# A change to a kernel

A Trainium2 kernel in raw Bass. Each change is traced through the code before it is run; then its result is given, and at the end why.

## The inputs

From the reference program:

~~~python
kernel_name = 'mk_decoder_preln_d2_seqx_r8_137bc7'
~~~

The reference program's inputs, by name, type and shape:

~~~text
x: float32 [2, 256, 128]
ctx_768: float32 [2, 512, 96]
L0_attn_mask: bool [256, 256]
L0_attn_Wq: float32 [128, 128]
L0_attn_Wk: float32 [128, 128]
L0_attn_Wv: float32 [128, 128]
L0_attn_Wout: float32 [128, 128]
L0_xattn_Wq: float32 [128, 512]
L0_xattn_Wk: float32 [96, 512]
L0_xattn_Wv: float32 [96, 512]
L0_xattn_Wout: float32 [512, 128]
L0_xattn_bout: float32 [128]
L0_ffn_g_info: float32 [12, 2, 128]
L0_ffn_W_qkv: float32 [128, 384]
L0_ffn_W_proj: float32 [128, 128]
L0_ffn_b_proj: float32 [128]
L1_attn_Wq: float32 [128, 128]
L1_attn_Wk: float32 [128, 128]
L1_attn_Wv: float32 [128, 128]
L1_attn_Wbeta: float32 [128, 16]
L1_attn_Wg: float32 [128, 128]
L1_attn_Wout: float32 [128, 128]
L1_attn_ln_g: float32 [128]
L1_attn_ln_b: float32 [128]
L1_xattn_Wq: float32 [128, 1024]
L1_xattn_Wk: float32 [96, 1024]
L1_xattn_Wv: float32 [96, 1024]
L1_xattn_Wo: float32 [1024, 128]
L1_xattn_bo: float32 [128]
L1_ffn_W_fc: float32 [512, 128]
L1_ffn_ln_w: float32 [512]
L1_ffn_ln_b: float32 [512]
L1_ffn_W_proj: float32 [128, 512]
~~~

## The kernel

This version passes the check below. Parts that the changes do not touch are left out, as marked.

~~~python
from contextlib import ExitStack
import numpy as np
import concourse.bass as bass
from concourse import mybir
ALU = mybir.AluOpType
ACT = mybir.ActivationFunctionType
AX = mybir.AxisListType.X
AXY = mybir.AxisListType.XY
F32 = mybir.dt.float32
F16 = mybir.dt.float16
P = 128
B = 2
S = 256
T = B * S
NT = T // P
D = 128
SC = 512
DC = 96
NC_T = B * SC // P
REG = 5
H16 = 16
LN_EPS = 1e-5
LN_EXP = "natural_log_exp_and_others"
BIG = 32768.0
C_ID, C_BLK, C_BIAS = 0, 128, 132
NCF = C_BIAS + 4
R_SEL, R_POS, R_NEG = 0, 8 * 128, 9 * 128
NCH = 10 * 128
def constants():
# ... lines 30 to 36 left out
    for j in range(8):
        half[:, R_SEL + j * P:R_SEL + (j + 1) * P] = p[:, None] == (p[None, :] // 8) * 8 + j
    half[0, R_POS:R_POS + P] = p % 32 == 25
    half[0, R_NEG:R_NEG + P] = p % 32 == 26
    return c, half
class Phase:
    def __init__(self, name, heads, dh, layer):
        self.name, self.heads, self.dh, self.layer = name, heads, dh, layer
        self.small = dh == 8
        self.U = heads // (4 if self.small else 2)
        self.scale = dh ** -0.5
PHASES = {ph.name: ph for ph in (
    Phase("attn0", 16, 8, 0), Phase("cross0", 8, 64, 1), Phase("mixer", 16, 8, 2), Phase("cross1", 16, 64, 4))}
def job(kind, ph="", b=0, u=0, i=0):
    return kind, ph, b, u, i
def prepare(name, b, p):
    return job("prep" if PHASES[name].small else "Q", name, b, p)
WITHIN = ("S", "turn", "M", "PV", "dT", "den", "div", "norm", "put", "mask", "prep", "Q")
def attentions(*parts):
    units = [(name, b, u, k0) for name, b, k0 in parts for u in range(PHASES[name].U)]
    steps = {s: [] for s in range(-10, 2 * len(units) + 2)}
    for k, (name, b, u, start) in enumerate(units):
        def put(step, late, kind, i=0):
            steps[max(step, start + late + 2 * u, -10)].append(job(kind, name, b, u, i))
        never = -100
        if PHASES[name].small:
            if u % 2 == 0:
                steps[max(2 * k - 9, start + u, -10)].append(job("prep", name, b, u // 2))
            put(2 * k - 7, 1, "mask")
            put(2 * k - 5, 2, "M", 0)
            put(2 * k - 4, 3, "M", 1)
            put(2 * k - 3, 4, "turn")
        else:
            if u % 2 == 0:
                steps[max(2 * k - 6, start + u, -10)].append(job("Q", name, b, u // 2))
            put(2 * k - 5, 1, "M", 0)
            put(2 * k - 4, 2, "M", 1)
            put(2 * k - 3, 3, "turn")
        for i in range(2):
            put(2 * k + i, never, "S", i)
        if PHASES[name].small:
            for kind, step in (("PV", 2), ("dT", 3), ("div", 3)):
                put(2 * k + step, never, kind)
        else:
            for kind, step, i in (("PV", 1, 0), ("PV", 2, 1), ("den", 3, 0), ("norm", 3, 0)):
                put(2 * k + step, never, kind, i)
    for s, js in steps.items():
        js.sort(key=lambda j: WITHIN.index(j[0]))
        n = sum(WITHIN.index(j[0]) < WITHIN.index("put") for j in js)
        steps[s] = (js[:n], [], js[n:])
    return steps
def place_in(steps, jobs):
    for s, js in jobs.items():
        steps[s][1].extend(js)
def line(steps):
    return [j for s in sorted(steps) for part in steps[s] for j in part]
def norm_jobs(n, b):
    return [job("ln", "", b, n), job("ln2", "", b, n), job("xt", "", b, n)]
def small_tail(name, b):
    return [job("zT", name, b), job("out", name, b)]
def cross_tail(name, b):
    return [job("out", name, b)]
def mixer_front(b):
    return norm_jobs(2, b) + [job("qt", "mixer", b), job("kq", "mixer", b), job("sim", "mixer", b),
                              job("simT", "mixer", b), job("vs", "mixer", b)]
def registers(b):
    return [job(k, "mixer", b) for k in ("qx", "rs", "rt", "rv")]
def delta(b):
    return norm_jobs(3, b) + [job(k, "", b) for k in ("dp", "dg", "dn", "dt")] + \
        [job("sp", "", b, m) for m in range(4)] + [job(k, "", b) for k in ("oT", "dl", "dl2", "yT", "dout")]
def feed(b):
    return norm_jobs(5, b) + [job(k, "", b) for k in ("ff1", "fl", "fl2", "fT", "ff2")]
def schedule():
    a0, x0, f0, y1 = "attn0", "cross0", "mixer", "cross1"
    K0, K1 = ([job("K", n, 0, u) for u in range(PHASES[n].U)] for n in (x0, y1))
    V0, V1 = [job("V", x0, 0, i) for i in range(4)], [job("V", y1, 0, i) for i in range(8)]
    def norm(n, b):
        return [[j] for j in norm_jobs(n, b)]
    one = attentions((a0, 0, -9), (a0, 1, -3), (x0, 0, 12), (x0, 1, 20))
    (ln, ln2, xt), (ln_, ln2_, xt_) = norm(0, 0), norm(0, 1)
    head = ln + ln_ + ln2 + xt + [job("kq", a0, 0)]
    place_in(one, {-8: ln2_, -7: xt_, -4: [job("kq", a0, 1)], -2: [job("vs", a0, 0)], -1: [job("vs", a0, 1)], 0: [job("ctx")]})
    (ln, ln2, xt), (ln_, ln2_, xt_) = norm(1, 0), norm(1, 1)
    (mln, mln2, mxt) = norm(2, 0)
    zT, out = small_tail(a0, 0)
    zT_, out_ = small_tail(a0, 1)
    mix = mixer_front(0)[3:]
    place_in(one, {
        3: [K0[0]], 6: [K0[1]], 8: [K0[2]],
        9: [zT, V0[0]], 10: [out] + ln + [V0[1]], 11: ln2 + [V0[2]] + xt, 12: [K0[3]],
        17: [zT_], 18: [out_] + ln_, 19: ln2_ + [V0[3]] + xt_,
        25: cross_tail(x0, 0) + mln, 26: mln2, 27: mxt, 28: mix[:2], 29: mix[2:3], 31: mix[3:]})
    (ln, ln2, xt) = norm(2, 1)
    qt, kq, sim, simT, vs = mixer_front(1)[3:]
    classes = cross_tail(x0, 1) + ln + V1[0:2] + ln2 + xt + [qt, sim, kq, V1[2], simT, vs, job("cls", f0)] + V1[3:5]
    two = attentions((f0, 0, -9), (f0, 1, -4))
    qx, rs, rt, rv = registers(0)
    qx_, rs_, rt_, rv_ = registers(1)
    (ln, ln2, xt), (ln_, ln2_, xt_), (ln4, ln24, xt4) = norm(3, 0), norm(3, 1), norm(4, 0)
    zT, out = small_tail(f0, 0)
    zT_, out_ = small_tail(f0, 1)
    dp, dg, dn, dt, s0, s1, s2, s3, oT, dl, dl2, yT, dout = delta(0)[3:]
    place_in(two, {
        -9: [V1[5]], -6: K1[0:1], -4: K1[1:2], -2: K1[2:3], -1: K1[3:4],
        1: [qx], 3: [rs], 7: [rt], 9: [rv, zT], 10: [out, qx_] + ln, 11: ln2 + [rs_], 12: xt, 13: [dp], 14: [dg, dn, rt_],
        16: [dt], 17: [s0]})
    ends = [rv_, zT_, s1, K1[4], s2, out_] + ln_ + [V1[6], s3, K1[5], oT, dl] + ln2_ + xt_ + [dl2, K1[6], yT, V1[7], dout] \
        + ln4 + [K1[7]] + ln24 + xt4
    three = attentions((y1, 0, -9), (y1, 1, 11))
    dp, dg, dn, dt, s0, s1, s2, s3, oT, dl, dl2, yT, dout = delta(1)[3:]
    (ln, ln2, xt), (ln_, ln2_, xt_) = norm(4, 1), norm(5, 0)
    ff1, fl, fl2, fT, ff2 = feed(0)[3:]
    tern = [job("tern", i=i) for i in range(2)]
    place_in(three, {
        -6: [dp], -4: [dg, dn], -2: [dt], -1: [s0], 0: [s1], 1: [s2], 2: [s3], 4: [oT], 5: [dl], 6: [dl2],
        7: [yT], 8: [dout] + ln, 9: ln2, 10: xt,
        13: [job("gsum")], 14: [job("tg")], 15: tern[:1], 16: [job("tt")], 18: cross_tail(y1, 0) + ln_, 19: ln2_, 20: xt_,
        21: tern[1:], 22: [job("tt", i=1)], 23: [ff1], 24: [job("bt"), fl], 25: [fl2], 26: [fT], 28: [ff2]})
    return head + line(one) + classes + line(two) + ends + line(three) + cross_tail(y1, 1) + feed(1)
INPUTS = {
    "x": (B, S, D), "ctx": (B, SC, DC),
    "a_Wq": (D, D), "a_Wk": (D, D), "a_Wv": (D, D), "a_Wo": (D, D),
    "c0_Wq": (D, 512), "c0_Wk": (DC, 512), "c0_Wv": (DC, 512), "c0_Wo": (512, D), "c0_bo": (D,),
    "m_g": (12, 2, D), "m_Wqkv": (D, 3 * D), "m_Wo": (D, D), "m_bo": (D,),
    "d_Wq": (D, D), "d_Wk": (D, D), "d_Wv": (D, D), "d_Wbeta": (D, H16), "d_Wg": (D, D), "d_Wo": (D, D),
    "d_lng": (D,), "d_lnb": (D,),
    "c1_Wq": (D, 1024), "c1_Wk": (DC, 1024), "c1_Wv": (DC, 1024), "c1_Wo": (1024, D), "c1_bo": (D,),
    "f_Wfc": (512, D), "f_lnw": (512,), "f_lnb": (512,), "f_Wpj": (D, 512),
}
def decoder(nc, g, cf, ch, out):
    plan = schedule()
    BANKS = {k: n for n, ks in ((2, ("prep", "M", "S", "ctx", "K", "V", "dp", "dt", "sp", "ff1", "fT")),
                                (1, ("xt", "kq", "vs", "turn", "Q", "zT", "out", "qt", "simT", "qx", "rs", "rt", "rv", "dg", "oT",
                                     "yT", "dout", "ff2", "tg", "tt", "bt", "dT"))) for k in ks}
    nth, place, seen, banks, until = {}, {}, {}, {}, {}
    at, count_of, holder = 0, [0] * 6, [None] * 6
    for j in plan:
        seen[j[0]] = seen.get(j[0], 0) + 1
        nth[j] = seen[j[0]]
        n = 1 if j[0] == "PV" and PHASES[j[1]].small else BANKS.get(j[0], 0)
        if n:
            if at + n > 6:
# ... lines 179 to 185 left out
    for kind, name, b, u, i in plan:
# ... lines 187 to 196 left out
    def count(kind, ph="", b=0, u=0, i=0):
        return nth[kind, ph, b, u, i]
    with ExitStack() as ctx:
        def sb(name, shape, dt=F32):
            return ctx.enter_context(nc.sbuf_tensor(name, shape, dt))
        sems = {}
        def sem(name):
            if name not in sems:
                sems[name] = ctx.enter_context(nc.semaphore(name))
            return sems[name]
# ... lines 207 to 220 left out
        spread = sb("spread", [P, 1024])
        spread_k, spread_q = ({part: spread[:, (2 * x + k) * 256:(2 * x + k + 1) * 256].bitcast(F16)
                               for k, part in enumerate("hl")} for x in range(2))
        wo2 = {"cross0": sb("wo_c0", [P, 4, D]), "cross1": spread[:].rearrange("p (u n) -> p u n", u=8)}
        brow = {n: sb("brow_" + n, [1, D]) for n in ("cross0", "mixer", "cross1", "feed")}
# ... lines 226 to 228 left out
        qg, qgsq = sb("qg", [P, D]), sb("qgsq", [P, D])
        x = sb("x", [P, NT, D])
        xn = sb("xn", [P, NT, D])
        xnT = sb("xnT", [P, T])
        stats = sb("stats", [P, NT, 6])
        mv = sb("mv", [P, 8, NT, 2])
        rstd, rt1, rt2 = sb("rstd", [P, 8, NT]), sb("rt1", [P, 8, NT]), sb("rt2", [P, 8, NT])
        ctxT = sb("ctxT", [DC, NC_T * P])
        V = sb("V", [P, NC_T, 1024])
        Khl_a = sb("Khl_a", [P, 2, 4, B * SC], F16)
        Qhl = sb("Qhl", [P, 3, 2, T], F16)
        Pc = sb("Pc", [P, 4, 1024])
        Psum = sb("Psum", [P, 2, 512])
        Zs = sb("Zs", [P, 2, 512])
        mxw = sb("mxw", [P, 2, 2, P])
        negm = sb("negm", [P, 2, S], F16)
        one_row = sb("one_row", [P, P], F16)
        small_kv = sb("small_kv", [P, 4096])
        V8 = small_kv[:, 0:2048].rearrange("p (t h c) -> p t h c", t=NT, h=16)
        KQ = small_kv[:, 2048:4096].bitcast(F16).rearrange("p (x u t) -> p x u t", x=2, u=4)
        Khl_b = small_kv[:].bitcast(F16).rearrange("p (x u t) -> p x u t", x=2, u=4)
        Qm = sb("Qm", [P, 4, 4, S], F16)
        mx8 = sb("mx8", [P, 2, 2, 4])
        mrow = sb("mrow", [4, 2, S], F16)
        Ps = sb("Ps", [P, 4, 1024])
        zn_late = Ps[:].rearrange("p a (u t) -> p (a u) t", u=2)
        mid = sb("mid", [P, 2048])
        hl16 = mid[:, 0:1024].bitcast(F16).rearrange("p (b x t) -> p b x t", b=B, x=2)
        Zc = sb("Zc", [P, 2, S])
        zt = sb("zt", [P, NT, 16, 8])
        zTb = zt[:].rearrange("p (b t) h d -> p b (t h d)", b=B)
        rd8 = sb("rd8", [P, 2, 2, 4])
        gn, n2 = sb("gn", [P, 3, H16]), sb("n2", [P, B, 3, 2 * H16])
        dot, sim = sb("dot", [P, B, 2 * H16]), sb("sim", [P, NT])
        simrow = zTb[0:1, :, :]
        ext = sb("ext", [1, 4])
        cls_q, cls_k = (Psum[0:1, k, :].bitcast(F16).rearrange("p (c b s) -> p c b s", c=2, b=B) for k in range(2))
        qx = sb("qx", [P, B, 4, REG], F16)
        Qx = sb("Qx", [P, B, 4, 32], F16)
        mreg = sb("mreg", [P, B, 3])
        Preg = mid[:, 1024:1536].rearrange("p (b s) -> p b s", b=B)
        PregT = mid[:, 1536:2048].rearrange("p (b k q) -> p b k q", b=B, k=2)
        scratch = sb("scratch", [P, 5120])
        def room(a, n):
            return scratch[:, a:a + n]
# ... lines 274 to 302 left out
        fcT, pjT = mid[:, 1536:1792].bitcast(F16), mid[:, 1792:2048].bitcast(F16)
        def keys(name, part, u):
            return (Khl_a if u < 4 else Khl_b)[:, part, u % 4, :]
        PS = ctx.enter_context(nc.psum_tensor("PS", [P, 6, 512], F32))
        ACC = ctx.enter_context(nc.psum_tensor("ACC", [P, 2, 512], F32))
        def slot(j):
            return PS[:, banks[j][0]:banks[j][0] + banks[j][2], :]
        def freed(j):
            return sem(f"bank_free{banks[j][0]}")
        def after(engine, kind, name="", b=0, u=0, i=0):
            first, n, _ = banks[kind, name, b, u, i]
            engine.wait_ge(sem(f"bank_free{first}"), n)
        def tiles(b):
            return range(2 * b, 2 * b + 2)
        def cols(b):
            return slice(b * S, (b + 1) * S)
        def tok(r):
            return r.rearrange("p (t d) -> p t d", t=2)
# ... lines 321 to 325 left out
            def load(dst, src, name):
                sp.dma_start(dst, src).then_inc(sem(name), 16)
            def bcast(v):
                return v.unsqueeze(0).to_broadcast([P, v.shape[0]])
            def row(v):
                return v.unsqueeze(0)
# ... lines 332 to 385 left out
        def _(pool):
            v = nc.gpsimd
            done = {}
            def alone(ins, name):
                done[name] = done.get(name, 0) + 1
                ins.then_inc(sem(name), 1)
                pool.wait_ge(sem(name), done[name])
# ... lines 393 to 423 left out
            for j in plan:
# ... lines 425 to 427 left out
                elif kind == "dg":
# ... lines 429 to 435 left out
                    for k, w in enumerate((lng, lnb)):
                        v.tensor_tensor(tok(d_gate_w[k]), tok(d_gate[2]),
                                        w[:].unsqueeze(1).to_broadcast([P, 2, D]), ALU.mult).then_inc(sem("gates_set"), 1)
                elif kind == "sp":
                    n = nth[j]
# ... lines 441 to 460 left out
        def _(pe):
            mm, transpose = nc.tensor.matmul, nc.tensor.transpose
            def take(j):
                for first, n in until[j]:
                    pe.wait_ge(sem(f"bank_free{first}"), n)
                return slot(j)
            def turn_tokens(dst, src):
                for t in range(2):
                    last = transpose(dst[:, t * P:(t + 1) * P], src(t), ident)
                return last
            def by_token(dst, w, b, width=P):
                for k, t in enumerate(tiles(b)):
                    last = mm(dst[:, k * width:(k + 1) * width], xnT[:, t * P:(t + 1) * P], w, start=True, stop=True)
                return last
            def maxima(j):
                kind, name, b, u, i = j
                small = PHASES[name].small
                if i == 0:
                    if small:
                        pe.wait_ge(sem("masked"), 4 * count("mask", name, b, u))
                    else:
                        after(pe, "Q", name, b, u // 2)
# ... lines 483 to 496 left out
            def scores(j):
# ... lines 498 to 505 left out
                        last = mm(dst[:, k, :], KQ[:, 0, u, b * S + k * P:b * S + (k + 1) * P],
                                  Qm[:, c % 4, 2 * i:2 * i + 2, :], start=True, stop=True)
                else:
                    q = Qhl[:, qbuf[name, b, u // 2], :, (u % 2) * S:(u % 2 + 1) * S]
                    for k in range(2):
                        kt = slice(b * SC + (2 * i + k) * P, b * SC + (2 * i + k + 1) * P)
                        for n, (kp, qp) in enumerate(((0, 0), (0, 1), (1, 0))):
                            for e in range(2):
                                r = slice(64 * e, 64 * e + 64)
                                mm(dst[:, e, k * S:(k + 1) * S], keys(name, kp, u)[r, kt], q[r, qp, :],
                                   start=(n == 0 and k == 0), stop=False)
                    if i == 0:
                        after(pe, "turn", name, b, u)
                    for e in range(2):
                        r = slice(64 * e, 64 * e + 64)
                        last = mm(dst[:, e, :], one_row[r, :], negm[r, c % 2, :].unsqueeze(1).to_broadcast([64, 2, S]),
                                  start=False, stop=True)
                last.then_inc(sem("ring"), 1)
            def values(j):
                kind, name, b, u, i = j
                if PHASES[name].small:
                    c = rank[True, name, b, u]
                    after(pe, "S", name, b, u, 0)
                    after(pe, "S", name, b, u, 1)
                    after(pe, "vs", name, b)
                    dst = take(j)
                    for k in range(2):
                        for h in range(4):
                            last = mm(dst[32 * h:32 * h + 32, 0, 0:S], V8[:, 2 * b + k, 4 * u + h, :],
                                      Ps[:, 2 * (c % 2) + h // 2, (2 * k + h % 2) * S:(2 * k + h % 2 + 1) * S],
                                      start=(k == 0), stop=(k == 1), tile_position=(0, 32 * h))
                    last.then_inc(sem("ring"), 1)
                    return
                c = rank[False, name, b, u]
                after(pe, "S", name, b, u, i)
                if i == 0:
                    if c >= 2:
                        pe.wait_ge(sem("norm_done"), count("norm", *halves[False][c - 2]))
                    after(pe, "V", name, 0, 2 * b + 1 if name == "cross0" else 4 * b + 3)
                for k in range(2):
                    kt = 2 * i + k
                    for e in range(2):
                        last = mm(ACC[64 * e:64 * e + 64, c % 2, 0:S], V[:, b * 4 + kt, (2 * u + e) * 64:(2 * u + e + 1) * 64],
                                  Pc[:, 2 * (c % 2) + i, (2 * e + k) * S:(2 * e + k + 1) * S],
                                  start=(kt == 0), stop=(kt == 3), tile_position=(0, 64 * e))
                last.then_inc(sem("pv_cross"), 1)
            for j in plan:
# ... lines 553 to 562 left out
                elif kind == "turn":
# ... lines 564 to 568 left out
                    if small:
                        turn_tokens(dst[0:4, 0, :], lambda t: mx8[:, c % 2, t, :]).then_inc(sem("ring"), 1)
                    else:
                        turn_tokens(dst[:, 0, :], lambda t: mxw[:, c % 2, t, :]).then_inc(sem("ring"), 1)
                elif kind == "den":
                    c = rank[False, name, b, u]
# ... lines 575 to 579 left out
                elif kind == "dT":
                    c = rank[True, name, b, u]
                    after(pe, "PV", name, b, u)
                    dst = take(j)
                    turn_tokens(dst[:, 0, :], lambda t: Zc[:, c % 2, t * P:(t + 1) * P]).then_inc(sem("ring"), 1)
                elif kind == "xt":
                    if u == 0 and b == 0:
                        pe.wait_ge(sem("cst_in"), 16)
                    pe.wait_ge(sem("xn_done"), count("ln2", "", b, u))
                    dst = take(j)
                    turn_tokens(dst[:, 0, :], lambda t: xn[:, 2 * b + t, :]).then_inc(sem("ring"), 1)
                elif kind == "kq":
                    after(pe, "xt", "", b, PHASES[name].layer)
# ... lines 593 to 672 left out
                elif kind == "out":
                    pe.wait_ge(sem("norm_done"), count("norm", name, b, last_unit[name]))
                    pe.wait_ge(sem("wo0_in" if name == "cross0" else "wo1_in"), 32)
                    dst = take(j)
# ... lines 677 to 711 left out
                elif kind == "rt":
                    pe.wait_ge(sem("reg_done"), b + 1)
                    dst = take(j)
                    turn_tokens(dst[:, 0, :], lambda t: Preg[:, b, t * P:(t + 1) * P]).then_inc(sem("ring"), 1)
                elif kind == "rv":
                    after(pe, "rt", name, b)
# ... lines 718 to 753 left out
                elif kind == "oT":
                    pe.wait_ge(sem("d_sum"), b + 1)
                    dst = take(j)
                    turn_tokens(dst[:, 0, :], lambda t: d_acc[:, t * P:(t + 1) * P]).then_inc(sem("ring"), 1)
                elif kind == "yT":
                    pe.wait_ge(sem("d_y"), b + 1)
                    dst = take(j)
                    turn_tokens(dst[:, 0, :], lambda t: d_otok[:, t, :]).then_inc(sem("ring"), 1)
                elif kind == "dout":
                    after(pe, "yT", "", b)
# ... lines 764 to 820 left out
        def _(act):
            A = nc.scalar.activation
            chain = [0]
            def then(ins):
                chain[0] += 1
                ins.then_inc(sem("act_step"), 1)
                act.wait_ge(sem("act_step"), chain[0])
            def arrived(j):
                act.wait_ge(sem("ring"), place[j] + 1)
                return slot(j)
            def inverse_root(k, b):
                t = slice(2 * b, 2 * b + 2)
                then(A(rt1[:, k, t], rt2[:, k, t], ACT.Ln))
                return A(rstd[:, k, t], rt1[:, k, t], ACT.Exp, scale=-0.5)
            nc.scalar.preload_act_table_set(LN_EXP)
            for j in plan:
                kind, name, b, u, i = j
                if kind == "S":
# ... lines 839 to 841 left out
                    if i == 0 and c >= 2:
                        if small:
                            after(act, "PV", *halves[True][c - 2])
                        else:
                            act.wait_ge(sem("pv_cross"), count("PV", *halves[False][c - 2], 1))
                            act.wait_ge(sem("sums_done"), 3 * (c - 1))
                    to = (Ps if small else Pc)[:, 2 * (c % 2) + i, :]
                    e = A(to, src.rearrange("p a c -> p (a c)"), ACT.Exp, scale=PHASES[name].scale)
                    e.then_inc(freed(j), 1)
                elif kind == "turn":
                    small = PHASES[name].small
                    c = rank[small, name, b, u]
                    src = arrived(j)
                    if small:
                        if c >= 2:
                            act.wait_ge(sem(f"rows{c % 2}"), 64 * (c // 2))
                        A(mrow[:, c % 2, :], src[0:4, 0, 0:S], ACT.Identity).then_inc(freed(j), 1)
                    else:
                        A(negm[:, c % 2, :], src[:, 0, 0:S], ACT.Identity, scale=-1.0).then_inc(freed(j), 1)
                elif kind == "PV" and PHASES[name].small:
                    c = rank[True, name, b, u]
                    src = arrived(j)
                    A(Zc[:, c % 2, :], src[:, 0, 0:S], ACT.Identity).then_inc(freed(j), 1)
                elif kind == "den":
                    c = rank[False, name, b, u]
                    act.wait_ge(sem("den_ready"), nth[j])
                    if c >= 2:
                        act.wait_ge(sem("norm_done"), count("norm", *halves[False][c - 2]))
                    then(A(Zs[:, c % 2, 0:S], ACC[:, c % 2, S:2 * S], ACT.Ln))
                    A(Zs[:, c % 2, S:2 * S], Zs[:, c % 2, 0:S], ACT.Exp, scale=-1.0).then_inc(sem("inv_done"), 1)
                elif kind == "ln":
                    act.wait_ge(sem("var_done"), nth[j])
                    inverse_root(u, b).then_inc(sem("root_done"), 1)
                elif kind == "xt":
                    src = arrived(j)
                    if u == 5:
                        A(x5[:, 0, cols(b)], src[:, 0, 0:S], ACT.Identity).then_inc(sem("x5_high"), 1)
                    else:
                        A(xnT[:, cols(b)], src[:, 0, 0:S], ACT.Identity).then_inc(freed(j), 1)
                elif kind == "kq":
                    src = arrived(j)
                    A(hl16[:, b, 0, :], src[:, 0, :], ACT.Identity).then_inc(sem("kq_high"), 1)
                elif kind == "prep":
                    src = arrived(j)
                    A(KQ[:, :, 2 * u:2 * u + 2, cols(b)], src.rearrange("p x (u t) -> p x u t", u=2), ACT.Identity,
# ... lines 887 to 897 left out
                elif kind == "K":
                    src = arrived(j)
                    A(keys(name, 0, u), src.rearrange("p a c -> p (a c)"), ACT.Identity).then_inc(sem("k_high"), 1)
                elif kind == "V":
                    src = arrived(j)
                    to = V[:, 2 * u:2 * u + 2, 0:512] if name == "cross0" else V[:, u, :].rearrange("p (a c) -> p a c", a=2)
                    A(to, src, ACT.Identity).then_inc(freed(j), 1)
                elif kind == "Q":
                    src = arrived(j)
                    A(Qhl[:, qbuf[name, b, u], 0, :], src[:, 0, :], ACT.Identity).then_inc(sem("q_high"), 1)
                elif kind == "zT":
                    src = arrived(j)
                    A(zTb[:, b, :], src[:, 0, 0:S], ACT.Identity).then_inc(freed(j), 1)
                elif kind == "qt":
                    src = arrived(j)
                    A(qsq[b], src[:, 0, 0:S], ACT.Square).then_inc(sem("q_squared"), 1)
                elif kind == "sim":
                    act.wait_ge(sem("norms2"), b + 1)
                    then(A(n2[:, b, 1, :], n2[:, b, 0, :], ACT.Ln))
                    A(n2[:, b, 1, :], n2[:, b, 1, :], ACT.Exp, scale=-0.5).then_inc(sem("norms_root"), 1)
                    if b == 0:
                        then(A(gn[:, 1, :], gn[:, 0, :], ACT.Ln))
                        A(gn[:, 1, :], gn[:, 1, :], ACT.Exp, scale=-0.5).then_inc(sem("norms_root"), 1)
                elif kind == "simT":
                    src = arrived(j)
                    A(simrow[:, b, :], src[0:1, 0, 0:S], ACT.Identity).then_inc(freed(j), 1)
                elif kind == "qx":
                    src = arrived(j)
# ... lines 926 to 936 left out
                elif kind == "dp":
# ... lines 938 to 941 left out
                    A(d_sq, src[:, 0, :], ACT.Square).then_inc(freed(j), 1)
                    A(beta[:], d_raw[:, 768:800], ACT.Exp, scale=-1.0).then_inc(sem("d_ebeta"), 1)
                elif kind == "dg":
                    src = arrived(j)
                    if b == 1:
                        act.wait_ge(sem("gates_set"), 2)
                    A(d_gate[0], src[:, 0, 0:S], ACT.Identity).then_inc(sem("act_side"), 1)
                    then(A(d_gate[1], src[:, 0, 0:S], ACT.Exp, scale=-1.0))
                    then(A(d_gate[1], d_gate[1], ACT.Ln, bias=1.0))
                    A(d_gate[1], d_gate[1], ACT.Exp, scale=-1.0).then_inc(freed(j), 1)
                elif kind == "dn":
                    act.wait_ge(sem("d_n2"), b + 1)
                    then(A(kqn[:, 1, :], kqn[:, 0, :], ACT.Ln, scale=65536.0))
                    A(kqn[:, 1, :], kqn[:, 1, :], ACT.Exp, scale=-0.5).then_inc(sem("d_root"), 1)
                elif kind == "dt":
                    src = arrived(j)
                    A(d_hl[:, 0, :], src[:, 0, :], ACT.Identity).then_inc(sem("act_side"), 1)
                    A(d_kbvT, src[:, 1, :], ACT.Identity).then_inc(sem("d_high"), 1)
                elif kind == "sp":
                    n = nth[j]
# ... lines 962 to 970 left out
                    act.wait_ge(sem("d_kk"), n)
                    A(d_kkv[:, 0:2 * S], d_kkv[:, 0:2 * S], ACT.Identity, bias=1.0).then_inc(sem("d_decay"), 1)
                elif kind == "oT":
                    src = arrived(j)
# ... lines 975 to 979 left out
                elif kind == "yT":
                    src = arrived(j)
                    act.wait_ge(sem("gates_set"), 2 * b + 2)
                    A(d_gate[2], src[:, 0, 0:S], ACT.Identity).then_inc(freed(j), 1)
                elif kind == "tt":
                    src = arrived(j)
                    if i == 0:
                        A(fcT, src[:, 0, :], ACT.Identity).then_inc(freed(j), 1)
                    else:
                        after(act, "tg")
                        A(pjT, src[:, 0, :], ACT.Identity).then_inc(sem("pjT_done"), 1)
                        for a in range(4):
                            last = A(pjw[:, a * P:(a + 1) * P], src[:, 0, a * P:(a + 1) * P], ACT.Identity,
                                     scale=lnw4[:, a:a + 1])
                        last.then_inc(freed(j), 1)
                        after(act, *j)
                        A(pjwh[:, 0, :], pjw, ACT.Identity).then_inc(sem("pjw_high"), 1)
                elif kind == "bt":
                    src = arrived(j)
                    A(brow["feed"][:], src[0:1, 0, 0:P], ACT.Identity).then_inc(freed(j), 1)
                elif kind == "ff1":
                    src = arrived(j)
# ... lines 1002 to 1009 left out
                elif kind == "fT":
                    src = arrived(j)
                    A(hT[b][:, 0, :], src.rearrange("p a c -> p (a c)"), ACT.Identity).then_inc(sem("hT_high"), 1)
        @block.vector
        def _(dve):
            v = nc.vector
            chain = [0]
            def then(ins):
                chain[0] += 1
                ins.then_inc(sem("dve_step"), 1)
                dve.wait_ge(sem("dve_step"), chain[0])
            def arrived(j):
                dve.wait_ge(sem("ring"), place[j] + 1)
                return slot(j)
            def variance(k, b, src, name):
                for t in range(2):
                    last = v.bn_stats(stats[:, 2 * b + t, :], src(t))
                then(last)
                for t in range(2):
                    last = v.bn_aggr(mv[:, k, 2 * b + t, :], stats[:, 2 * b + t, :])
                then(last)
                t = slice(2 * b, 2 * b + 2)
                v.tensor_scalar(rt2[:, k, t], mv[:, k, t, 1], LN_EPS, None, ALU.add).then_inc(sem(name), 1)
            def refine(k, b):
                t = slice(2 * b, 2 * b + 2)
                then(v.tensor_tensor(rt1[:, k, t], rstd[:, k, t], rstd[:, k, t], ALU.mult))
                then(v.scalar_tensor_tensor(rt1[:, k, t], rt1[:, k, t], -0.5, rt2[:, k, t], ALU.mult, ALU.mult))
                then(v.scalar_tensor_tensor(rstd[:, k, t], rt1[:, k, t], 1.5, rstd[:, k, t], ALU.add, ALU.mult))
            def scaled(k, b, to, src):
                for t in range(2):
                    n = 2 * b + t
                    last = v.tensor_scalar(to(t), src(t), mv[:, k, n, 0:1], rstd[:, k, n:n + 1], ALU.subtract, ALU.mult)
                return last
            def residual(j, op):
                b = j[2]
                src = arrived(j)
                xs = x[:, 2 * b:2 * b + 2, :]
                v.tensor_tensor(xs, xs, tok(src[:, 0, 0:S]), op).then_inc(freed(j), 1)
            for j in plan:
# ... lines 1049 to 1072 left out
                elif kind == "norm":
                    c = rank[False, name, b, u]
                    dst, t, r = zn[name][:, u, cols(b)], Zs[:, c % 2, 0:S], Zs[:, c % 2, S:2 * S]
                    dve.wait_ge(sem("inv_done"), count("den", name, b, u))
                    v.tensor_tensor(t, ACC[:, c % 2, S:2 * S], r, ALU.mult).then_inc(sem("dve_side"), 1)
                    then(v.tensor_tensor(dst, ACC[:, c % 2, 0:S], r, ALU.mult))
                    v.scalar_tensor_tensor(dst, t, 2.0, dst, ALU.subtract, ALU.mult).then_inc(sem("norm_done"), 1)
                elif kind == "ln":
                    if u == 0:
                        dve.wait_ge(sem(f"x_in{b}"), 16)
                    variance(u, b, lambda t: x[:, 2 * b + t, :], "var_done")
                elif kind == "ln2":
                    dve.wait_ge(sem("root_done"), count("ln", "", b, u))
                    refine(u, b)
                    scaled(u, b, lambda t: xn[:, 2 * b + t, :], lambda t: x[:, 2 * b + t, :]).then_inc(sem("xn_done"), 1)
                elif kind == "xt" and u == 5:
                    src = arrived(j)
                    dve.wait_ge(sem("x5_high"), b + 1)
                    v.tensor_tensor(x5[:, 1, cols(b)], src[:, 0, 0:S], x5[:, 0, cols(b)], ALU.subtract)\
                        .then_inc(freed(j), 1)
                elif kind == "kq":
                    src = arrived(j)
                    dve.wait_ge(sem("kq_high"), nth[j])
                    v.tensor_tensor(hl16[:, b, 1, :], src[:, 0, :], hl16[:, b, 0, :], ALU.subtract)\
                        .then_inc(freed(j), 1)
                elif kind == "mask":
                    c = rank[True, name, b, u]
                    after(dve, "prep", name, b, u // 2)
                    if c >= 4:
                        dve.wait_ge(sem("ring"), place["S", *halves[True][c - 4], 1] + 1)
                    for h in range(4):
                        v.tensor_scalar(Qm[:, c % 4, h, :], KQ[:, 1, u, cols(b)],
                                        cst[:, C_BLK + h:C_BLK + h + 1], None, ALU.mult).then_inc(sem("masked"), 1)
                elif kind == "K":
                    src = arrived(j)
                    dve.wait_ge(sem("k_high"), nth[j])
                    v.tensor_tensor(keys(name, 1, u), src.rearrange("p a c -> p (a c)"), keys(name, 0, u), ALU.subtract)\
                        .then_inc(freed(j), 1)
                elif kind == "Q":
                    src = arrived(j)
                    dve.wait_ge(sem("q_high"), nth[j])
                    q = Qhl[:, qbuf[name, b, u], :, :]
                    v.tensor_tensor(q[:, 1, :], src[:, 0, :], q[:, 0, :], ALU.subtract)\
                        .then_inc(freed(j), 1)
                elif kind == "out":
                    if name == "attn0":
                        then(v.tensor_tensor(xs, xs, xn[:, 2 * b:2 * b + 2, :], ALU.add))
                    residual(j, ALU.add if PHASES[name].small else ALU.subtract)
                    after(dve, *j)
                elif kind == "qt":
                    src = arrived(j)
                    dve.wait_ge(sem("q_squared"), b + 1)
                    dve.wait_ge(sem("qg_in"), 16)
                    if b == 0:
                        then(v.tensor_tensor(qgsq[:], qg[:], qg[:], ALU.mult))
                        v.tensor_reduce(gn[:, 0, :], qgsq[:].rearrange("p (h d) -> p h d", d=8), AX, ALU.add)\
                            .then_inc(sem("dve_side"), 1)
                    v.tensor_reduce(n2[:, b, 0, :], qsq[b].rearrange("p (a d) -> p a d", d=8), AX, ALU.add)\
                        .then_inc(sem("norms2"), 1)
                    ins = v.tensor_tensor(tok(qdot[b]), tok(src[:, 0, 0:S]), qg[:].unsqueeze(1).to_broadcast([P, 2, D]),
                                          ALU.mult)
                    ins.then_inc(freed(j), 1)
                    after(dve, *j)
                    v.tensor_reduce(dot[:, b, :], qdot[b].rearrange("p (a d) -> p a d", d=8), AX, ALU.add)\
                        .then_inc(sem("dve_side"), 1)
                elif kind == "sim":
                    dve.wait_ge(sem("norms_root"), 2 if b == 0 else 3)
                    for n, r in ((n2[:, b, :, :], None), (gn[:], None))[0:2 if b == 0 else 1]:
# ... lines 1141 to 1191 left out
                elif kind == "dn":
# ... lines 1193 to 1195 left out
                    then(v.tensor_reduce(kqn[:, 0, :], heads(d_sq), AX, ALU.add))
                    v.tensor_scalar(kqn[:, 0, :], kqn[:, 0, :], 1e-24, None, ALU.max).then_inc(sem("d_n2"), 1)
                    dve.wait_ge(sem("d_ebeta"), b + 1)
                    then(v.tensor_scalar(beta[:], beta[:], 1.0, None, ALU.add))
# ... lines 1200 to 1271 left out
                elif kind == "fl2":
                    dve.wait_ge(sem("h_rstd"), b + 1)
                    refine(7, b)
                    scaled(7, b, lambda t: hb[b][:, t, :], lambda t: hb[b][:, t, :]).then_inc(sem("h_norm"), 1)
                elif kind == "fT":
                    src = arrived(j)
# ... lines 1278 to 1282 left out
NAMES = {
# ... lines 1284 to 1294 left out
def kernel(**inputs):
# ... lines 1296 to 1301 left out
    for name in INPUTS:
        a = _np.ascontiguousarray(inputs[NAMES[name]])
        arrays[f"in_{name}_dram"] = a
        aps[name] = nc.dram_tensor(f"in_{name}_dram", a.shape, _mybir.dt.from_np(a.dtype), kind="ExternalInput").ap()
    consts = []
    for name, a in zip(("const32", "const16"), constants()):
        arrays[f"in_{name}_dram"] = a
        consts.append(nc.dram_tensor(f"in_{name}_dram", a.shape, _mybir.dt.from_np(a.dtype), kind="ExternalInput").ap())
    out = nc.dram_tensor("out_0_dram", (B, S, D), _mybir.dt.float32, kind="ExternalOutput").ap()
# ... lines 1311 to 1314 left out
~~~

## The check

Each version is built for the chip and then run in the instruction-level simulator with its race detector on. The run must end, and the outputs must be finite and agree with the reference within bounds. A version can fail by a data race, a semaphore race, a deadlock, NaN or inf, wrong values, a read of memory that it has not written, or a refusal by the build. The simulator fills memory that was never written with NaN and refuses most reads of bytes that still belong to an earlier tile.

## Change 1, to the kernel above

~~~diff
--- before.py
+++ after.py
@@ -51,13 +51,13 @@
     return kind, ph, b, u, i
 def prepare(name, b, p):
     return job("prep" if PHASES[name].small else "Q", name, b, p)
-WITHIN = ("S", "turn", "M", "PV", "dT", "den", "div", "norm", "put", "mask", "prep", "Q")
+WITHIN = ("S", "turn", "div", "norm", "mask", "V", "K", "Q", "prep", "M", "K2", "Q2", "PV", "dT", "den")
 def attentions(*parts):
     units = [(name, b, u, k0) for name, b, k0 in parts for u in range(PHASES[name].U)]
-    steps = {s: [] for s in range(-10, 2 * len(units) + 2)}
+    steps = {s: [] for s in range(-10, 2 * len(units) + 3)}
     for k, (name, b, u, start) in enumerate(units):
         def put(step, late, kind, i=0):
-            steps[max(step, start + late + 2 * u, -10)].append(job(kind, name, b, u, i))
+            steps[max(step, start + late + 2 * u, -10)].append(job(kind, name, b, u // 2 if kind in ("Q", "Q2") else u, i))
         never = -100
         if PHASES[name].small:
             if u % 2 == 0:
@@ -68,28 +68,27 @@
             put(2 * k - 3, 4, "turn")
         else:
             if u % 2 == 0:
-                steps[max(2 * k - 6, start + u, -10)].append(job("Q", name, b, u // 2))
+                put(2 * k - 8, 0, "Q")
+                put(2 * k - 8, 0, "Q2")
             put(2 * k - 5, 1, "M", 0)
             put(2 * k - 4, 2, "M", 1)
             put(2 * k - 3, 3, "turn")
         for i in range(2):
             put(2 * k + i, never, "S", i)
         if PHASES[name].small:
-            for kind, step in (("PV", 2), ("dT", 3), ("div", 3)):
+            for kind, step in (("PV", 2), ("dT", 3), ("div", 4)):
                 put(2 * k + step, never, kind)
         else:
-            for kind, step, i in (("PV", 1, 0), ("PV", 2, 1), ("den", 3, 0), ("norm", 3, 0)):
+            for kind, step, i in (("PV", 1, 0), ("PV", 2, 1), ("den", 3, 0), ("norm", 4, 0)):
                 put(2 * k + step, never, kind, i)
-    for s, js in steps.items():
-        js.sort(key=lambda j: WITHIN.index(j[0]))
-        n = sum(WITHIN.index(j[0]) < WITHIN.index("put") for j in js)
-        steps[s] = (js[:n], [], js[n:])
     return steps
 def place_in(steps, jobs):
     for s, js in jobs.items():
-        steps[s][1].extend(js)
+        steps[s] += js
 def line(steps):
-    return [j for s in sorted(steps) for part in steps[s] for j in part]
+    def within(j):
+        return WITHIN.index(j[0]) if j[0] in WITHIN else len(WITHIN)
+    return [j for s in sorted(steps) for j in sorted(steps[s], key=within)]
 def norm_jobs(n, b):
     return [job("ln", "", b, n), job("ln2", "", b, n), job("xt", "", b, n)]
 def small_tail(name, b):
@@ -108,27 +107,26 @@
     return norm_jobs(5, b) + [job(k, "", b) for k in ("ff1", "fl", "fl2", "fT", "ff2")]
 def schedule():
     a0, x0, f0, y1 = "attn0", "cross0", "mixer", "cross1"
-    K0, K1 = ([job("K", n, 0, u) for u in range(PHASES[n].U)] for n in (x0, y1))
-    V0, V1 = [job("V", x0, 0, i) for i in range(4)], [job("V", y1, 0, i) for i in range(8)]
+    K0, K1 = ([[job("K", n, 0, u), job("K2", n, 0, u)] for u in range(PHASES[n].U)] for n in (x0, y1))
+    V0, V1 = [[job("V", x0, 0, i)] for i in range(4)], [[job("V", y1, 0, i)] for i in range(8)]
     def norm(n, b):
         return [[j] for j in norm_jobs(n, b)]
-    one = attentions((a0, 0, -9), (a0, 1, -3), (x0, 0, 12), (x0, 1, 20))
+    one = attentions((a0, 0, -9), (a0, 1, -3), (x0, 0, 13), (x0, 1, 21))
     (ln, ln2, xt), (ln_, ln2_, xt_) = norm(0, 0), norm(0, 1)
     head = ln + ln_ + ln2 + xt + [job("kq", a0, 0)]
     place_in(one, {-8: ln2_, -7: xt_, -4: [job("kq", a0, 1)], -2: [job("vs", a0, 0)], -1: [job("vs", a0, 1)], 0: [job("ctx")]})
     (ln, ln2, xt), (ln_, ln2_, xt_) = norm(1, 0), norm(1, 1)
-    (mln, mln2, mxt) = norm(2, 0)
+    mln, mln2, mxt = norm(2, 0)
     zT, out = small_tail(a0, 0)
     zT_, out_ = small_tail(a0, 1)
-    mix = mixer_front(0)[3:]
+    qt, kq, sim, simT, vs = mixer_front(0)[3:]
     place_in(one, {
-        3: [K0[0]], 6: [K0[1]], 8: [K0[2]],
-        9: [zT, V0[0]], 10: [out] + ln + [V0[1]], 11: ln2 + [V0[2]] + xt, 12: [K0[3]],
-        17: [zT_], 18: [out_] + ln_, 19: ln2_ + [V0[3]] + xt_,
-        25: cross_tail(x0, 0) + mln, 26: mln2, 27: mxt, 28: mix[:2], 29: mix[2:3], 31: mix[3:]})
-    (ln, ln2, xt) = norm(2, 1)
+        3: K0[0], 6: K0[1], 8: K0[2], 10: [zT] + V0[0], 11: [out] + ln + V0[1], 12: ln2 + V0[2], 13: xt + K0[3],
+        18: [zT_], 19: [out_] + ln_ + V0[3], 20: ln2_, 21: xt_,
+        27: cross_tail(x0, 0) + mln, 28: mln2, 29: mxt, 30: [qt, sim], 31: [kq], 32: [vs], 33: [simT]})
+    ln, ln2, xt = norm(2, 1)
     qt, kq, sim, simT, vs = mixer_front(1)[3:]
-    classes = cross_tail(x0, 1) + ln + V1[0:2] + ln2 + xt + [qt, sim, kq, V1[2], simT, vs, job("cls", f0)] + V1[3:5]
+    classes = V1[0] + cross_tail(x0, 1) + ln + V1[1] + V1[2] + ln2 + xt + [qt, sim, kq, vs] + V1[3] + [simT, job("cls", f0)]
     two = attentions((f0, 0, -9), (f0, 1, -4))
     qx, rs, rt, rv = registers(0)
     qx_, rs_, rt_, rv_ = registers(1)
@@ -137,21 +135,20 @@
     zT_, out_ = small_tail(f0, 1)
     dp, dg, dn, dt, s0, s1, s2, s3, oT, dl, dl2, yT, dout = delta(0)[3:]
     place_in(two, {
-        -9: [V1[5]], -6: K1[0:1], -4: K1[1:2], -2: K1[2:3], -1: K1[3:4],
-        1: [qx], 3: [rs], 7: [rt], 9: [rv, zT], 10: [out, qx_] + ln, 11: ln2 + [rs_], 12: xt, 13: [dp], 14: [dg, dn, rt_],
-        16: [dt], 17: [s0]})
-    ends = [rv_, zT_, s1, K1[4], s2, out_] + ln_ + [V1[6], s3, K1[5], oT, dl] + ln2_ + xt_ + [dl2, K1[6], yT, V1[7], dout] \
-        + ln4 + [K1[7]] + ln24 + xt4
-    three = attentions((y1, 0, -9), (y1, 1, 11))
+        -8: V1[4], 1: [qx], 3: [rs], 7: [rt], 9: [rv], 10: [zT, qx_] + K1[0], 11: [out] + ln, 12: ln2 + [rs_] + K1[1], 13: xt,
+        14: [dp] + V1[5], 15: [dg, dn, rt_] + K1[2], 16: K1[3], 17: [dt], 18: [s0]})
+    ends = [rv_] + K1[4] + [zT_, s1] + V1[6] + [out_] + ln_ + [s2] + K1[5] + [s3] + ln2_ + V1[7] + xt_ + [oT, dl] + K1[6] \
+        + [dl2, yT] + K1[7] + [dout] + ln4 + ln24 + xt4
+    three = attentions((y1, 0, -9), (y1, 1, 13))
     dp, dg, dn, dt, s0, s1, s2, s3, oT, dl, dl2, yT, dout = delta(1)[3:]
     (ln, ln2, xt), (ln_, ln2_, xt_) = norm(4, 1), norm(5, 0)
     ff1, fl, fl2, fT, ff2 = feed(0)[3:]
     tern = [job("tern", i=i) for i in range(2)]
     place_in(three, {
-        -6: [dp], -4: [dg, dn], -2: [dt], -1: [s0], 0: [s1], 1: [s2], 2: [s3], 4: [oT], 5: [dl], 6: [dl2],
-        7: [yT], 8: [dout] + ln, 9: ln2, 10: xt,
-        13: [job("gsum")], 14: [job("tg")], 15: tern[:1], 16: [job("tt")], 18: cross_tail(y1, 0) + ln_, 19: ln2_, 20: xt_,
-        21: tern[1:], 22: [job("tt", i=1)], 23: [ff1], 24: [job("bt"), fl], 25: [fl2], 26: [fT], 28: [ff2]})
+        -9: [dp], -8: [dg, dn], -5: [dt], -4: [s0], -2: [s1], 0: [s2], 2: [s3], 4: [oT], 5: [dl], 6: [dl2],
+        8: [yT], 9: [dout], 10: ln, 11: ln2, 12: xt,
+        14: [job("gsum")], 16: [job("tg")], 17: tern[:1], 20: cross_tail(y1, 0) + ln_ + [job("tt")], 21: ln2_, 22: xt_ + tern[1:],
+        24: [ff1, job("tt", i=1)], 25: [fl], 26: [fl2], 27: [fT], 28: [job("bt")], 29: [ff2]})
     return head + line(one) + classes + line(two) + ends + line(three) + cross_tail(y1, 1) + feed(1)
 INPUTS = {
     "x": (B, S, D), "ctx": (B, SC, DC),
@@ -1103,17 +1100,19 @@
                     for h in range(4):
                         v.tensor_scalar(Qm[:, c % 4, h, :], KQ[:, 1, u, cols(b)],
                                         cst[:, C_BLK + h:C_BLK + h + 1], None, ALU.mult).then_inc(sem("masked"), 1)
-                elif kind == "K":
-                    src = arrived(j)
-                    dve.wait_ge(sem("k_high"), nth[j])
+                elif kind == "K2":
+                    k = job("K", name, b, u)
+                    src = arrived(k)
+                    dve.wait_ge(sem("k_high"), nth[k])
                     v.tensor_tensor(keys(name, 1, u), src.rearrange("p a c -> p (a c)"), keys(name, 0, u), ALU.subtract)\
-                        .then_inc(freed(j), 1)
-                elif kind == "Q":
-                    src = arrived(j)
-                    dve.wait_ge(sem("q_high"), nth[j])
+                        .then_inc(freed(k), 1)
+                elif kind == "Q2":
+                    k = job("Q", name, b, u)
+                    src = arrived(k)
+                    dve.wait_ge(sem("q_high"), nth[k])
                     q = Qhl[:, qbuf[name, b, u], :, :]
                     v.tensor_tensor(q[:, 1, :], src[:, 0, :], q[:, 0, :], ALU.subtract)\
-                        .then_inc(freed(j), 1)
+                        .then_inc(freed(k), 1)
                 elif kind == "out":
                     if name == "attn0":
                         then(v.tensor_tensor(xs, xs, xn[:, 2 * b:2 * b + 2, :], ALU.add))
~~~

### Trace

1. Hunks in order.
 - `WITHIN` is reordered. It gains V, K, K2 and Q2, loses "put", and "S" still stands before "turn".
 - `steps` ranges one step further. `put` halves u for Q and Q2.
 - Large Q moves from `steps[max(2 * k - 6, start + u, -10)]` to `put(2 * k - 8, 0, "Q")`, with Q2 beside it. This touches the Qhl buffers and the order of PSUM slots.
 - "div" and "norm" move one step later (ACC, Zs, zn).
 - The three-part steps become one list. `line` sorts each step by `within`, and kinds not in `WITHIN` go last.
 - `schedule`: K pairs and V singles become lists, starts become 13 and 21 for cross0 and 13 for cross1 b=1, and most placements shift.
 - DVE: the second half of K and Q becomes jobs K2 and Q2, which use the slot, `k_high`/`q_high` count and `bank_free` of the K or Q job.

2. Do all step indices exist? `one` has 4+4+4+4 = 16 units, so the steps run -10..34. The last norm is at 2*15+4 = 34 and simT is at 33. `two` has 8 units and steps -10..18, with s0 at 18 and the last div at 2*7+4 = 18. `three` has 16 units and steps to 34. No KeyError arises here.

3. Are all K and V jobs still in the plan? V0[0..2] sit at 10, 11 and 12, and V0[3] at 19. K0[0..3] sit at 3, 6, 8 and 13. V1[0..3] are in `classes`, V1[4] and V1[5] in `two`, V1[6] and V1[7] in `ends`. K1[0..3] are in `two` and K1[4..7] in `ends`. Each appears once.

4. Do K2 and Q2 find their slot? `k = job("K", name, b, u)` is the tuple that placement uses, and Q2 gets `u // 2` through `put`, as Q does. The DVE waits on `ring` for K, then on `k_high` at `nth[k]`, and releases `freed(k)`. K2 and Q2 are not in `BANKS`, so no slot is taken for them. Within a step the sort puts K before K2 and Q before Q2. This closes.

5. Can Q overwrite a Qhl buffer still in use? Qhl holds 3 pairs. The pair starting at unit k reuses the buffer of pair k-6 under rotation (the assignment of `qbuf` is left out). The last S of that pair belongs to unit k-5, at step 2(k-5)+1 = 2k-9. Q is at 2k-8 or later. PE issues those S matmuls first, and the Trainium skill's TensorE page says matmuls complete in program order, so the `ring` wait of Q covers them. Closed.

6. K1[4] writes Khl_b, which aliases V8 and KQ. The mixer's last PV is at 2*7+2 = 16 in `two`, and `rv_` heads `ends` directly before K1[4]. The ACT write waits for the `ring` of the K matmul, which is behind both on PE. V1[0] overwrites V after cross0's last PV at step 32, by the same ordering. Closed.

7. Does each S still come after the turn it needs? The consumer, for the large attentions:
 `if i == 0: after(pe, "turn", name, b, u)`
 It waits until `bank_free` of the turn's bank reaches the count of that turn's release. The release is the ACT's `A(negm[:, c % 2, :], ...).then_inc(freed(j), 1)`, which itself waits `ring` for the turn's transposes on PE. `after(dve, *j)` following a job's own release shows that the count includes that release.
 - Trip cross1 b=0, k=0, start -9: turn at max(-3, -9+3+0) = -3, S at 0. Good.
 - Middle trip cross1 b=0, k=7, u=7: turn at max(11, -9+3+14 = 8) = 11, S at 14. Good.
 - Small units, attn0 b=1, k=4, start -3: turn at max(5, -3+4) = 5, S at 8. Good.
 - cross0 b=0, u=0: attn0 supplies units 0..7, so k=8 and start is 13. `put(2 * k - 3, 3, "turn")` gives max(13, 13+3+0) = 16. `put(2 * k + i, never, "S", i)` gives max(16, 13-100+0) = 16 for i=0. Both are in step 16.

8. How does step 16 order them? `sorted(steps[s], key=within)` uses `WITHIN.index`: "S" is 0 and "turn" is 1. S for (cross0, 0, 0, 0) is therefore in front of its turn in the plan. Every engine walks `for j in plan`. PE reaches S, issues its score matmuls, then waits on `bank_free` for the turn. The transposes that would lead to that release stand later on the same PE queue. ACT is in the same position: its S job waits `ring` for the score's last matmul, which PE has not issued, ahead of its own turn job. Neither can move.

9. Could the awaited `bank_free` value be reached by another increment? A later user of that bank follows in the plan behind S on PE, and earlier users have lower counts. No other release supplies it.

10. The old start, to settle that this is a result of the change: with start 12 the turn was at max(13, 12+3) = 15, one step ahead of S at 16. Moving the start to 13 with late 3 puts both at 16. The same holds for u=1, k=9: turn at max(15, 18) = 18, S at 18. For cross0 b=1, k=12, start 21: turn 24, S 24. For cross1 b=1, k=8, start 13: turn 16, S 16.

11. A related earlier place: xt of layer 1, b=0 is placed at `13: xt + K0[3]`, and Q of cross0 b=0 falls at max(8, 13) = 13. "xt" is not in `WITHIN`, so it gets key 15 and goes after Q. Q projects the normalised tokens that xt writes to xnT. The wait of the PE's Q job is left out; if it waits on that xt as the printed kq job does with `after(pe, "xt", ...)`, PE already stops here for the same kind of reason. If it did not wait, Q would use the preceding contents of xnT. b=1 repeats this at 21, with `21: xt_`. For cross1 b=1, xt is at 12 and Q at 13, so that one is in order.

12. norm at 2k+4 against den at 2k+3: ACT den for c >= 2 waits for norm of c-2, at 2(k-2)+4 = 2k, ahead of den. PV i=0 at 2k+1 waits for the same norm, at 2k. Both are in order.

13. Weighing: K2/Q2, the buffer rotation, the aliases and the norm delay all close. The order of S before turn at step 16 of `one` is fixed by printed arithmetic and a printed wait, on every schedule; the Q before xt at step 13 likely stops PE even sooner. The forecast is that PE waits for a release that depends on its own later instruction, with ACT and DVE stalled behind it: a deadlock.

Verdict before the run: it deadlocks (chance of passing: 3 in 100).

### Result

The version deadlocked.

~~~text
DeadlockException: Deadlock detected!
simulate(): machine quiescent with 8 timeline(s) still parked — deadlock:
  Core 0: ACT waits for PE, PE waits for ACT.
  Core 0: ACT is stuck at I-3706 (Activation, kernel.py:904): ring (Sem152) is 69 and must be >= 70. PE I-908 (Matmult, kernel.py:650) would add 1, but comes 2 instructions after I-906, where PE is stuck; 281 more instructions would add to it.
  Core 0: PE is stuck at I-906 (EventSemaphore, just before kernel.py:650): bank_free0 (Sem129) is 20 and must be >= 21. ACT I-3708 (Activation, kernel.py:877) would add 1, but comes 1 instruction after I-3706, where ACT is stuck; 78 more instructions would add to it.
  Core 0: PL is stuck at I-208 (TensorTensor, kernel.py:417): bank_free0 (Sem129) is 20 and must be >= 23. ACT I-3708 (Activation, kernel.py:877) would add 1, but comes 1 instruction after I-3706, where ACT is stuck; 78 more instructions would add to it.
  Core 0: SP is stuck at I-126 (DMACopy, kernel.py:324): bank_free2 (Sem126) is 15 and must be >= 20. ACT I-3719 (Activation, kernel.py:857) would add 1, but comes 7 instructions after I-3706, where ACT is stuck; 60 more instructions would add to it.
  Core 0: DVE is stuck at I-4573 (EventSemaphore, just before kernel.py:1114): ring (Sem152) is 69 and must be >= 70. PE I-908 (Matmult, kernel.py:650) would add 1, but comes 2 instructions after I-906, where PE is stuck; 281 more instructions would add to it.
~~~

## Trying a fix

Step 11 found it: PE stops before Q (line 650) for bank_free0 21, the xt release at 877, while ACT at 904 and DVE at 1114 await ring 70. Steps 7 to 10's second fault needs starts 12, 20, 12, hence each xt by 11, 19, 11.

~~~diff
--- before.py
+++ after.py
@@ -112,5 +112,5 @@
     def norm(n, b):
         return [[j] for j in norm_jobs(n, b)]
-    one = attentions((a0, 0, -9), (a0, 1, -3), (x0, 0, 13), (x0, 1, 21))
+    one = attentions((a0, 0, -9), (a0, 1, -3), (x0, 0, 12), (x0, 1, 20))
     (ln, ln2, xt), (ln_, ln2_, xt_) = norm(0, 0), norm(0, 1)
     head = ln + ln_ + ln2 + xt + [job("kq", a0, 0)]
@@ -122,6 +122,6 @@
     qt, kq, sim, simT, vs = mixer_front(0)[3:]
     place_in(one, {
-        3: K0[0], 6: K0[1], 8: K0[2], 10: [zT] + V0[0], 11: [out] + ln + V0[1], 12: ln2 + V0[2], 13: xt + K0[3],
-        18: [zT_], 19: [out_] + ln_ + V0[3], 20: ln2_, 21: xt_,
+        3: K0[0], 6: K0[1], 8: K0[2], 10: [zT] + V0[0], 11: [out] + ln + V0[1] + ln2 + xt, 12: V0[2], 13: K0[3],
+        18: [zT_], 19: [out_] + ln_ + V0[3] + ln2_ + xt_,
         27: cross_tail(x0, 0) + mln, 28: mln2, 29: mxt, 30: [qt, sim], 31: [kq], 32: [vs], 33: [simT]})
     ln, ln2, xt = norm(2, 1)
@@ -140,5 +140,5 @@
     ends = [rv_] + K1[4] + [zT_, s1] + V1[6] + [out_] + ln_ + [s2] + K1[5] + [s3] + ln2_ + V1[7] + xt_ + [oT, dl] + K1[6] \
         + [dl2, yT] + K1[7] + [dout] + ln4 + ln24 + xt4
-    three = attentions((y1, 0, -9), (y1, 1, 13))
+    three = attentions((y1, 0, -9), (y1, 1, 12))
     dp, dg, dn, dt, s0, s1, s2, s3, oT, dl, dl2, yT, dout = delta(1)[3:]
     (ln, ln2, xt), (ln_, ln2_, xt_) = norm(4, 1), norm(5, 0)
@@ -147,5 +147,5 @@
     place_in(three, {
         -9: [dp], -8: [dg, dn], -5: [dt], -4: [s0], -2: [s1], 0: [s2], 2: [s3], 4: [oT], 5: [dl], 6: [dl2],
-        8: [yT], 9: [dout], 10: ln, 11: ln2, 12: xt,
+        8: [yT], 9: [dout], 10: ln, 11: ln2 + xt,
         14: [job("gsum")], 16: [job("tg")], 17: tern[:1], 20: cross_tail(y1, 0) + ln_ + [job("tt")], 21: ln2_, 22: xt_ + tern[1:],
         24: [ff1, job("tt", i=1)], 25: [fl], 26: [fl2], 27: [fT], 28: [job("bt")], 29: [ff2]})
~~~

Each xt now stands one step before its Q, and each late turn one step before its S, while S still precedes the next turn that rewrites negm. M keeps one place per step. Slots move from step 11 on; K or Q held until K2 or Q2 beside one M still fits six banks. The risk is what the deadlock hid: rv now precedes the mixer's last div of b=0, and left-out DMA or Pool waits may depend on the old order. Chance of passing: 74 in 100.

The patched version deadlocked.

~~~text
DeadlockException: Deadlock detected!
simulate(): machine quiescent with 12 timeline(s) still parked — deadlock:
  Core 0: ACT waits for PE, PE waits for ACT.
  Core 0: ACT is stuck at I-3946 (Activation, kernel.py:861): ring (Sem152) is 192 and must be >= 194. PE I-1960 (Matmult, kernel.py:485) would add 1, but comes 4 instructions after I-1956, where PE is stuck; 158 more instructions would add to it.
  Core 0: PE is stuck at I-1956 (EventSemaphore, just before kernel.py:485): bank_free2 (Sem126) is 48 and must be >= 49. ACT I-3979 (Activation, kernel.py:861) would add 1, but comes 18 instructions after I-3946, where ACT is stuck; 38 more instructions would add to it.
  Core 0: DVE is stuck at I-4902 (EventSemaphore, just before kernel.py:1189): bank_free2 (Sem126) is 48 and must be >= 49. ACT I-3979 (Activation, kernel.py:861) would add 1, but com
~~~

### A second try, on top of the first

The first fault is gone: the run passes every cross0 Q and turn and stops in the mixer, where another shows. ACT (861, small PV) has ring 192 of 194. PE, before M at 485, and DVE, before left-out line 1189, both want bank_free2 49; the message is cut in DVE's line. That line stands shortly before "dn", so likely in rv, and the wait is likely for the dT slot of unit 3, freed by its div. Change 1 moved div from 2k+3 to 2k+4: for k=3 from 9 to 10, but left rv of b=0 at 9. DVE then waits in rv for its own later div. A repair must put rv behind that div and before zT; step 10 does, since div sorts early. For b=1, rv_ already follows step 18's div.

~~~diff
--- before.py
+++ after.py
@@ -136,5 +136,5 @@
     dp, dg, dn, dt, s0, s1, s2, s3, oT, dl, dl2, yT, dout = delta(0)[3:]
     place_in(two, {
-        -8: V1[4], 1: [qx], 3: [rs], 7: [rt], 9: [rv], 10: [zT, qx_] + K1[0], 11: [out] + ln, 12: ln2 + [rs_] + K1[1], 13: xt,
+        -8: V1[4], 1: [qx], 3: [rs], 7: [rt], 10: [rv, zT, qx_] + K1[0], 11: [out] + ln, 12: ln2 + [rs_] + K1[1], 13: xt,
         14: [dp] + V1[5], 15: [dg, dn, rt_] + K1[2], 16: K1[3], 17: [dt], 18: [s0]})
     ends = [rv_] + K1[4] + [zT_, s1] + V1[6] + [out_] + ln_ + [s2] + K1[5] + [s3] + ln2_ + V1[7] + xt_ + [oT, dl] + K1[6] \
~~~

With rv at step 10, the div of unit 3 comes first on DVE and frees its dT slot, M and PV of that step are issued before rv, and zT still reads the tokens after both, as in the passing kernel. One more slot falls in step 10, none of it held across K2. The reading of the left-out wait is inferred, and later delta and feed placements were not yet reached, so a further hidden fault remains possible. Chance of passing: 77 in 100.

The patched version passed the check.

The run confirms that the check passes with both patches; it was not run on a chip, and no run tested the three start changes singly. It cures both stops by order alone. It gives up one step of each late start and part of the change's spreading: `ln2` and `xt` share steps with earlier jobs. The second cause guessed at DVE's left-out wait; the pass fits it, but does not show the line. The message names only a later small PV on ACT (861) as an instruction that would add to `bank_free2`, and does not name div.

## Why change 1 failed

The deciding rule, from code and message: each engine walks `for j in plan` in order, so a wait is never met when the release that it needs depends on an instruction behind that wait on the same engine. "xt" is not in `WITHIN`, so `len(WITHIN)` = 15 sorts it behind "Q" at 7. In the passing kernel xt of cross0's first batch was at 11 and Q at 12.

The second fault follows the same rule: a job placed by a fixed step does not move when its producer does. rv stayed while div moved. Before the change both were at step 9, and the three-part steps put div, sorted before "put", in front of the placed rv. That rv waits for div's release is likely, as its lines are left out.

A chip would hang too; the Trainium skill's page on debugging hangs names unsatisfiable semaphore waits as a cause.

The trace in hindsight. The trace reached the outcome by a wrong first cause. Steps 7 to 10 blame S before turn at step 16, and step 13 calls that fault fixed and Q before xt only likely, though likely sooner; the run stops sooner, at Q. Step 8's "PE reaches S" is false: PE is parked before Q's matmul. The S/turn order is a later fault, not reached in any run; the patched version lacks it, with cross0's first turn at 15 and S at 16. Step 11 found the real pair but left it conditional, because PE's Q wait is left out; the message settles that this wait exists. Step 5 rested on the left-out `qbuf`.

The trace missed the div/rv order. Step 1 notes that "div" moves, but step 12 follows only norm, den and PV i=0, and no step compares div with the jobs placed by hand in `two`.

To carry over. When a plan of jobs is re-sorted or shifted, list for each consumer the step and sort key of its producer, including kinds that the sort key does not name and consumers that stayed while the producer moved, and take the earliest inversion first.
